# A change to a kernel

A Trainium2 kernel in raw Bass. Each change is traced through the code before it is run; then its result is given, and at the end why.

## The reference

~~~python
import numpy as np
import jax
import jax.numpy as jnp
def _softmax(x, axis=-1):
    return jax.nn.softmax(x, axis=axis)
def _gelu(x):
    return jax.nn.gelu(x, approximate=True)
def _silu(x):
    return jax.nn.silu(x)
def _sigmoid(x):
    return jax.nn.sigmoid(x)
def _layernorm(x, axis=-1, eps=1e-5):
    m = jnp.mean(x, axis=axis, keepdims=True)
    v = jnp.var(x, axis=axis, keepdims=True)
    return (x - m) / jnp.sqrt(v + eps)
def _scatter_add(tgt, idx, src, axis=0):
    return tgt.at[idx].add(src)
def _segment_sum(src, seg, n):
    return jax.ops.segment_sum(src, seg, n)
kernel_name = 'mk_adj_preln_d1_adj_128_438da9'
def setup_inputs(seed: int = 0):
    np.random.seed(seed)
    _w = jnp.asarray
    def _rec_inputs():
        import jax
        import jax.numpy as jnp
        _gk = jax.random.key(seed)
        x = 0.0002279 + 0.9999 * jax.random.normal(jax.random.fold_in(_gk, 1), (8192, 128), jnp.float32)
        _a = jax.random.bernoulli(jax.random.fold_in(_gk, 2), 0.000488281, (8192, 8192))
        adj = _a.astype(jnp.int32)
        return x, adj
    x, adj = _rec_inputs()
    def _L0_gnn_setup():
        import jax, jax.numpy as jnp
        import numpy as np
        N, D = (8192, 128)
        key = jax.random.key(seed)
        k1, k2, k3 = jax.random.split(key, 3)
        adj = jax.random.randint(k1, (N, N), 0, 2, dtype=jnp.int32)
        emb = jax.random.normal(k2, (N, D), dtype=jnp.float32)
        attn = jax.random.normal(k3, (2 * D, 1), dtype=jnp.float32)
        return {'adj': adj, 'emb': emb, 'attn': attn}
    _L0_gnn_all = _L0_gnn_setup()
    _L0_gnn_in = {k: v for k, v in _L0_gnn_all.items() if k in ('attn', )}
    del _L0_gnn_all
    return {
        "x": x,
        "adj": adj,
        "L0_gnn_attn": _L0_gnn_in["attn"],
    }
def reference(x, adj, L0_gnn_attn):
    import jax
    import jax.numpy as jnp
    def _L0_gnn_ref(adj, emb, attn):
        import jax, jax.numpy as jnp
        import numpy as np
        N, D = (8192, 128)
        d = emb.shape[1]
        s_i = emb @ attn[:d]
        s_j = emb @ attn[d:]
        e = jax.nn.leaky_relu(s_i + s_j.T, negative_slope=0.2)
        neg_inf = jnp.float32(-1000000000.0)
        e = e + jnp.where(adj > 0, jnp.float32(0.0), neg_inf)
        alpha = jax.nn.softmax(e, axis=1)
        return alpha @ emb
    h = jnp.maximum(_layernorm(x, axis=-1), 0.0)
    x = x + _L0_gnn_ref(adj, h, L0_gnn_attn)
    return x
_drawn_inputs = setup_inputs
def setup_inputs(seed=0):
    import zlib
    import numpy as np
    out = dict(_drawn_inputs(seed))
    spreads = {}
    factors = {}
    for name, (base, spread) in spreads.items():
        noise = np.random.default_rng([zlib.crc32(name.encode()), seed]).standard_normal(out[name].shape)
        drawn = base * np.exp(spread * noise) if base else spread * noise
        out[name] = jnp.asarray(drawn.astype(out[name].dtype))
    for name, factor in factors.items():
        out[name] = (out[name] * factor).astype(out[name].dtype)
    return out
~~~

## The kernel

This version passes the check below. Parts that the changes do not touch are left out, as marked.

~~~python
import concourse.bass as bass
from concourse import mybir
from contextlib import ExitStack
def graph_attention_kernel(nc: bass.Bass, x: bass.AP, adj: bass.AP, attn: bass.AP, out: bass.AP):
    fp32, bf16, i32, fp8 = mybir.dt.float32, mybir.dt.bfloat16, mybir.dt.int32, mybir.dt.float8e3
    ALU = mybir.AluOpType
    ACT = mybir.ActivationFunctionType
    AX = mybir.AxisListType
    ds = bass.ds
    P = 128
    N, D = x.shape
    TILES = N // P
    PAIRS = TILES // 2
    HALF = N // 2
    CHUNKS = 8
    WORDS = N // CHUNKS
    BANK = 512
# ... lines 18 to 21 left out
    CODES = CAND * CHUNKS
# ... lines 23 to 27 left out
    LOW = -34
# ... lines 29 to 34 left out
    COLS = D + 4
    ONE, SJ, SI, ROW = D, D + 1, D + 2, D + 3
# ... lines 37 to 49 stand in the diff
    EPS = 1e-5
    CALM = 31.99
    XC = 4
    XT = TILES // XC
    RING = 3
    IDS = 4
# ... lines 56 to 58 left out
    LONE = 4
# ... lines 60 to 62 left out
    LONE_CAP = (64, 16)
# ... lines 64 to 77 left out
    with ctx:
        def sb(name, shape, dt):
            return ctx.enter_context(nc.sbuf_tensor(name, shape, dt))
        def pb(name, shape, dt):
            return ctx.enter_context(nc.psum_tensor(name, shape, dt))
        def sem(name):
            return ctx.enter_context(nc.semaphore(name))
        adj_ring = sb("adj_ring", [P, HALVES, HALF], i32)
        sign_ring = sb("sign_ring", [P, 4, HALF], fp8)
        h_all = sb("h_all", [P, TILES, COLS], fp32)
# ... lines 88 to 94 stand in the diff
        most = sb("most", [P, 1], fp32)
# ... lines 96 to 100 left out
        before = sb("before", [P, P], bf16)
# ... lines 102 to 107 stand in the diff
        floor = sb("floor", [P, 4, OWN], fp32)
# ... lines 109 to 133 left out
        key = sb("key", [P, TILES], fp32)
# ... lines 135 to 142 left out
        total = sb("total", [P, 2], fp32)
# ... lines 144 to 149 stand in the diff
        power_m = sb("power_m", [P, DEEP], i32)
        offset_m = sb("offset_m", [P, DEEP], fp32)
        id_m = sb("id_m", [P, DEEP], i32)
        si_m = sb("si_m", [P, 1], fp32)
        no_row_m = sb("no_row_m", [P, 1], fp32)
        row_m = sb("row_m", [P, 2], i32)
        score_m = sb("score_m", [P, DEEP], fp32)
        valid_m = sb("valid_m", [P, DEEP], fp32)
        leaky_m = sb("leaky_m", [P, DEEP], fp32)
# ... lines 159 to 169 stand in the diff
        over, crowded, in_list, spilled, severe_1, severe_no = (
# ... lines 171 to 176 left out
        rest_m = codes_flat[:, CODES:2 * CODES]
        taken = [0]
        def end(size, dt):
            at = taken[0]
# ... lines 181 to 190 left out
        def early(size, dt):
            at = early_taken[0]
# ... lines 193 to 231 left out
        rank = pb("rank", [P, BANK], fp32)
        listing = pb("listing", [P, BANK], fp32)
        far_t = words[0][:, 0:DW]
        far_u = words[1][:, 0:DW]
# ... lines 236 to 241 stand in the diff
        lone_spread = [rank[:, 448:448 + LONE_CAP[0]], words[0][:, BANK:BANK + LONE_CAP[1]]]
        lone_sum = [rank[0:LONE_CAP[0], 260:260 + ONE + 1], words[2][0:LONE_CAP[1], BANK:BANK + ONE + 1]]
        x_in = [sem(f"x_in{i}") for i in range(XC)]
# ... lines 245 to 250 stand in the diff
        setup = sem("setup")
# ... lines 252 to 274 left out
        flags_ready = sem("flags_ready")
        ranked = sem("ranked")
# ... lines 277 to 289 left out
        find_m = sem("find_m")
        id_m_ready = sem("id_m_ready")
# ... lines 292 to 300 stand in the diff
        lone_here_ready = [sem(f"lone_here_ready{b}") for b in range(2)]
# ... lines 302 to 315 left out
        sizes_ready = sem("sizes_ready")
# ... lines 317 to 339 left out
        FLAG = 6
# ... lines 341 to 348 stand in the diff
        LONE_IDS = 6
        FAR_STEPS = 11
        MIXES = {p: [p - 2] for p in range(2, PAIRS)}
        block = ctx.enter_context(nc.Block())
        @block.sync
        def _(sp):
# ... lines 355 to 392 left out
            sp.wait_ge(stored_m, 16 * SEGS)
# ... lines 394 to 396 left out
        def _(pool):
            nc.gpsimd.memset(half_neg[:, :], -0.5)
            nc.gpsimd.memset(eps[:, :], EPS)
            nc.gpsimd.memset(ones[:, :], 1.0)
# ... lines 401 to 406 stand in the diff
            nc.gpsimd.iota(place[0:32, :], pattern=[[1, WORDS // 32], [0, 32]], base=0, channel_multiplier=0,
                           allow_small_or_imprecise_dtypes=True)
            nc.gpsimd.iota(place[32:64, :], pattern=[[0, WORDS // 32], [1, 32]], base=0, channel_multiplier=0,
                           allow_small_or_imprecise_dtypes=True).then_inc(consts, 1)
            pool.wait_ge(consts, 2)
            for d in range(DIGITS):
                nc.gpsimd.affine_select(out=pack_w[:, d, :], in_=pack_w[:, d, :], compare_op=ALU.not_equal,
                                        fill=2.0 ** -LOW * 8 ** d * WORDS, base=0, pattern=[[-1, P]],
                                        channel_multiplier=1)
            nc.gpsimd.affine_select(out=ident[:, :], in_=ident[:, :], compare_op=ALU.not_equal, fill=1.0,
                                    base=0, pattern=[[-1, P]], channel_multiplier=1)
# ... lines 418 to 429 stand in the diff
            nc.gpsimd.iota(row_far[:, :], pattern=[[1, TILES]], base=int(FAR), channel_multiplier=TILES,
                           allow_small_or_imprecise_dtypes=True)
            nc.gpsimd.iota(h_all[:, :, ROW], pattern=[[1, TILES]], base=1, channel_multiplier=TILES,
                           allow_small_or_imprecise_dtypes=True)
            nc.gpsimd.memset(near_m[:, :, :], 0.0)
            nc.gpsimd.memset(x_m[:, :], 0.0).then_inc(near_zeroed, 1)
            pool.wait_ge(near_zeroed, 2)
            nc.gpsimd.memset(fill[:, 0:1], float(WORDS // 2))
            nc.gpsimd.memset(fill[:, 2 * OWN:2 * OWN + 1], float(WORDS // 2))
            nc.gpsimd.memset(floor[:, 0, 0:1], -1.0)
            nc.gpsimd.memset(floor[:, 2, 0:1], -1.0)
            nc.gpsimd.memset(fresh[:, 0:1], NOTHING).then_inc(consts, 1)
            last = slice((XC - 1) * XT, TILES)
            pool.wait_ge(scaled, 2 * XC)
            for t in range((XC - 1) * XT, TILES):
                nc.gpsimd.tensor_scalar(h_all[:, t, 0:D], x_all[:, t, :], rstd[:, t:t + 1], shift[:, t:t + 1],
                                        ALU.mult, ALU.add).then_inc(pool_scaled, 1)
            pool.wait_ge(pool_scaled, XT)
            nc.gpsimd.tensor_scalar(h_all[:, last, 0:D], h_all[:, last, 0:D], 0.0, None, ALU.max).then_inc(h_last, 1)
# ... lines 449 to 458 left out
            def gather_pair(p, slots=range(SLOTS)):
# ... lines 460 to 465 left out
                for k in slots:
                    pool.indirect_dma_start(
                        out=near[:, p % RING, k, :], out_offset=None, in_=table,
                        in_offset=bass.IndirectOffsetOnAxis(ap=near_id[:, p % IDS, k:k + 1], axis=0),
                        bounds_check=last_code, oob_is_err=False).then_inc(near_in[p % RING], 16)
            def gather_m(m, slots):
                if slots[0] == 0:
                    pool.wait_ge(id_m_ready, m + 1)
                    if m > 0:
                        pool.wait_ge(mixed_m_ready, m)
                for k in slots:
                    pool.indirect_dma_start(
                        out=near_m[:, k, :], out_offset=None, in_=table,
                        in_offset=bass.IndirectOffsetOnAxis(ap=id_m[:, k:k + 1], axis=0),
# ... lines 480 to 495 stand in the diff
                pool.indirect_dma_start(
                    out=lone_x[b], out_offset=None, in_=x,
                    in_offset=bass.IndirectOffsetOnAxis(ap=lone_id[b][:, 0:1], axis=0),
                    bounds_check=last_row, oob_is_err=False).then_inc(lone_x_in[b], 16)
            def store_lone(b):
                pool.wait_ge(lone_out_ready[b], 1)
                for e in range(2):
                    pool.wait_ge(stored[e], 16 * (((EARLY, PAIRS)[b] + 1 - e) // 2))
                pool.indirect_dma_start(
                    out=out, out_offset=bass.IndirectOffsetOnAxis(ap=lone_id[b][:, 0:1], axis=0),
# ... lines 506 to 512 stand in the diff
                else:
# ... lines 514 to 517 left out
                m = p // SEG - 1
                if m >= 0 and p % SEG < len(DEEP_PARTS):
# ... lines 520 to 525 stand in the diff
            tiles = pool.value_load(far_tiles[0:1, 0:1], min_val=1, max_val=TILES)
            parts = pool.value_load(far_parts[0:1, 0:1], min_val=1, max_val=DC)
            for e in range(2):
                pool.wait_ge(stored[e], 16 * PAIRS // 2)
# ... lines 530 to 542 left out
        def _(act):
            act.wait_ge(consts, 1)
            def sign_tile(t, halves=(0, 1)):
                for h in halves:
# ... lines 547 to 551 left out
                    nc.scalar.activation(bytes_of, adj_ring[:, n % HALVES, :].rearrange("p (d r i) -> p d r i", r=2, i=WORDS),
                                         ACT.Sign, bias=half_neg[:, :], saturate=False,
                                         accum_out=degree[:, t, h:h + 1]).then_inc(signed, 1)
# ... lines 555 to 558 left out
            def relu_quarter(c):
                act.wait_ge(scaled, 2 * c + 2)
                for t in range(c * XT, (c + 1) * XT):
                    nc.scalar.activation(h_all[:, t, 0:D], x_all[:, t, :], ACT.Relu,
                                         bias=shift[:, t:t + 1], scale=rstd[:, t:t + 1]).then_inc(h_ready, 1)
            def exp_pair(g):
                act.wait_ge(below_ready, g + 1)
# ... lines 566 to 573 stand in the diff
                if i >= 2:
# ... lines 575 to 578 left out
            def close_pair(g):
                act.wait_ge(closing_ready, g - BODY + 1)
# ... lines 581 to 596 left out
            def exp_lone(b, c):
                part = lone_p[b][c % len(lone_p[b])]
                act.wait_ge(lone_masked[b], c + 1)
                nc.scalar.activation(part, part, ACT.Exp).then_inc(lone_exp[b], 1)
# ... lines 601 to 604 left out
                    exp_lone(0, c)
# ... lines 606 to 615 stand in the diff
            act.wait_ge(signed, 4 * PAIRS)
            write_diagonals(BODY)
            exp_pair(BODY + 1)
            close_pair(BODY)
            write_diagonals(BODY + 1)
            exp_lone(LAST, 0)
            close_pair(BODY + 1)
            store_pair(BODY + 1)
# ... lines 624 to 629 stand in the diff
            tiles = act.value_load(far_tiles[0:1, 0:1], min_val=1, max_val=TILES)
            parts = act.value_load(far_parts[0:1, 0:1], min_val=1, max_val=DC)
            with act.Fori(0, tiles) as t:
                with act.Fori(0, parts) as c:
                    act.wait_ge(far_neg_ready, DC * t + c + 1)
                    act.sem_inc(act_passed, 1)
                    nc.scalar.activation(far_p, far_masked, ACT.Exp, bias=far_neg[:, :]).then_inc(far_exp, 1)
                    nc.scalar.activation(far_scale[:, :], far_old[:, :], ACT.Exp, bias=far_neg[:, :]) \
                        .then_inc(far_exp, 1)
# ... lines 639 to 645 stand in the diff
            def stats_quarter(c):
# ... lines 647 to 653 left out
                nc.vector.tensor_tensor(gap[:, cs], stats[:, cs, 1], stats[:, cs, 4], ALU.subtract).then_inc(setup, 1)
# ... lines 655 to 686 left out
            def max_tile(t):
# ... lines 688 to 691 left out
                for q in range(QUARTERS):
                    last = nc.vector.max(out=cand[:, p % 2, t % 2, 8 * q:8 * q + 8],
# ... lines 694 to 817 left out
            def flag_pair(p):
# ... lines 819 to 846 left out
                nc.vector.tensor_tensor(prior[:, p % 2, 1:2], prior[:, p % 2, 0:1], flag[:, p % 2, 0:1], ALU.add) \
                    .then_inc(flags_ready, 1)
            def key_pair(p):
                ts = slice(2 * p, 2 * p + 2)
                dve.wait_ge(ranked, p + 1)
# ... lines 852 to 854 left out
                for a in range(2):
                    nc.vector.tensor_scalar(one_hot[:, p % 2, a, :], entry[:, :], key[:, 2 * p + a:2 * p + a + 1],
                                            None, ALU.is_equal).then_inc(hot_ready, 1)
            def mark_severe():
                dve.wait_ge(keyed, PAIRS)
                nc.vector.tensor_scalar(over[:, :], excess[:, :], 0.0, None, ALU.is_gt).then_inc(sizing, 1)
                nc.vector.tensor_scalar(in_list[:, :], key[:, :], 0.0, None, ALU.is_lt).then_inc(sizing, 1)
                nc.vector.memset(far_run, 0.0).then_inc(sizing, 1)
# ... lines 863 to 869 stand in the diff
                nc.vector.tensor_tensor(severe_1[:, :], crowded[:, :], lost, ALU.max).then_inc(sizing, 1)
                dve.wait_ge(sizing, 6)
                nc.vector.tensor_tensor(severe[:, :], severe_1[:, :], spilled[:, :], ALU.max).then_inc(severe_ready, 1)
                dve.wait_ge(severe_ready, 1)
                nc.vector.scalar_tensor_tensor(far_rows[:, :], severe[:, :], -FAR, row_far[:, :], ALU.mult, ALU.add) \
                    .then_inc(sizing, 1)
            def size_loop():
# ... lines 877 to 880 left out
                nc.vector.tensor_reduce(last_no[:, :], severe_no[:, :], AX.X, ALU.max).then_inc(sizing, 1)
# ... lines 882 to 924 left out
            def add_pair(g, ks):
# ... lines 926 to 931 left out
                for k in ks:
                    for a in range(2):
                        slot = k if a == 0 else own + k if k < OWN else SLOTS - 1 - k
                        acc = x_all[:, 2 * g + a, :]
                        if k > 0:
                            dve.wait_ge(mixing, m + done - 1)
                        ins = nc.vector.scalar_tensor_tensor(
# ... lines 939 to 956 left out
            def find_deep(m):
# ... lines 958 to 961 left out
                nc.vector.tensor_copy(cand_m[:, :], listing[:, 0:CAND]).then_inc(find_m, 1)
                nc.vector.tensor_copy(si_m[:, :], listing[:, CAND:CAND + 1]).then_inc(find_m, 1)
                nc.vector.tensor_scalar(no_row_m[:, :], listing[:, CAND + 1:REC], 0.5, FAR, ALU.is_lt, ALU.mult) \
                    .then_inc(find_m, 1)
                dve.wait_ge(find_m, f + 3)
                nc.vector.scalar_tensor_tensor(row_m[:, m % 2:m % 2 + 1], listing[:, CAND + 1:REC], -1.0, no_row_m[:, :],
                                               ALU.add, ALU.add).then_inc(find_m, 1)
                nc.vector.tensor_tensor(
                    codes_m[:, :, :], cand_m[:, :].unsqueeze(2).broadcast_to([P, CAND, CHUNKS]),
                    code_mask[:, :].unsqueeze(1).broadcast_to([P, CAND, CHUNKS]), ALU.bitwise_and) \
                    .then_inc(find_m, 1)
                dve.wait_ge(find_m, f + 5)
                flat = codes_m[:, :, :].rearrange("p w c -> p (w c)")
                nc.vector.max(out=best_m[:, 0:8], in_=flat).then_inc(find_m, 1)
                dve.wait_ge(find_m, f + 6)
# ... lines 977 to 983 stand in the diff
                nc.vector.tensor_scalar(power_m[:, :], best_m[:, :].bitcast(i32), EXPONENT, None,
                                        ALU.bitwise_and).then_inc(find_m, 1)
                dve.wait_ge(find_m, f + 10)
                nc.vector.scalar_tensor_tensor(absent_m[:, :], unused_m[:, :], 1.0, best_m[:, :], ALU.add, ALU.add) \
                    .then_inc(find_m, 1)
                nc.vector.tensor_scalar(chunk_m[:, :], power_m[:, :], 2.0 / 3 / 2 ** MANTISSA, -2.0 / 3 * FIRST,
                                        ALU.mult, ALU.add).then_inc(find_m, 1)
                dve.wait_ge(find_m, f + 12)
                nc.vector.scalar_tensor_tensor(offset_m[:, :], chunk_m[:, :], float(WORDS),
                                               power_m[:, :].bitcast(fp32), ALU.mult, ALU.subtract).then_inc(find_m, 1)
                dve.wait_ge(find_m, f + 13)
                nc.vector.tensor_tensor(id_m[:, :], offset_m[:, :], absent_m[:, :], ALU.add).then_inc(id_m_ready, 1)
            def score_deep(m):
                s = SCORE_M * m
                dve.wait_ge(near_m_in, 16 * DEEP * (m + 1))
                nc.vector.tensor_scalar(score_m[:, :], near_m[:, :, SJ], si_m[:, 0:1], None, ALU.add) \
                    .then_inc(scoring_m, 1)
                dve.wait_ge(scoring_m, s + 1)
                nc.vector.scalar_tensor_tensor(valid_m[:, :], unused_m[:, :], NOTHING, score_m[:, :],
                                               ALU.mult, ALU.add).then_inc(scoring_m, 1)
                dve.wait_ge(scoring_m, s + 2)
# ... lines 1005 to 1039 stand in the diff
                dve.wait_ge(bounds_ready, 5)
# ... lines 1041 to 1054 left out
            def lone_compact(b):
# ... lines 1056 to 1060 left out
                form = [P, LONE, widths[b]]
# ... lines 1062 to 1107 left out
            def lone_part(b, c):
                lt = TILES // LONE_PARTS[b]
                ts = slice(c * lt, (c + 1) * lt)
                form = [P, lt, LONE_CAP[b]]
# ... lines 1112 to 1125 left out
            def lone_add(c):
                n = LONE_MARK + LONE_HOT + LONE_IDS
                acc = lone_acc[0:LONE_CAP[0], :]
# ... lines 1129 to 1174 left out
            nc.vector.tensor_reduce(extreme[:, 0:1], h_all[:, :, SJ], AX.X, ALU.max).then_inc(extreme_ready, 1)
            nc.vector.tensor_reduce(extreme[:, 1:2], h_all[:, :, SJ], AX.X, ALU.min, negate=True) \
                .then_inc(extreme_ready, 1)
            dve.wait_ge(h_summed, 1)
            dve.wait_ge(near_zeroed, 2)
            nc.vector.memset(mean_row[:, D:COLS], 0.0).then_inc(h_mean_ready, 1)
            nc.vector.tensor_scalar(mean_row[:, 0:D], listing[0:1, 0:D], 1.0 / N, None, ALU.mult) \
                .then_inc(h_mean_ready, 1)
            dve.wait_ge(consts, 4)
            max_tile(0)
            dve.wait_ge(extreme_turned, 1)
            nc.vector.tensor_reduce(extreme_t[:, :], rank[0:2, 0:P], AX.X, ALU.max).then_inc(extreme_t_ready, 1)
# ... lines 1187 to 1193 left out
            nc.vector.tensor_copy(top_sj[:, :], rank[:, 128:129]).then_inc(bounds_ready, 1)
# ... lines 1195 to 1201 left out
            for p in range(1, PAIRS):
                mixes = MIXES.get(p, [])
                m = p // SEG - 1
# ... lines 1205 to 1210 stand in the diff
                if p == PAIRS - 1:
                    find_row_a()
                if m >= 0 and p % SEG == DEEP_MIX:
                    score_deep(m)
# ... lines 1215 to 1224 stand in the diff
                    for g in mixes:
# ... lines 1226 to 1228 left out
                    find_row_b()
# ... lines 1230 to 1235 stand in the diff
                    score_pair(BODY + 1)
                    lone_mark(LAST)
                    key_pair(p)
                    weigh_pair(BODY + 1)
                    lone_compact(LAST)
                    find_deep(SEGS - 1)
# ... lines 1242 to 1250 left out
                lone_close(p)
# ... lines 1252 to 1257 stand in the diff
            dve.wait_ge(sizing, SIZING)
            with dve.Fori(0, tiles) as t:
                with dve.Fori(0, parts) as c:
# ... lines 1261 to 1290 left out
                    nc.vector.tensor_reduce(far_part[:, :], far_masked, AX.X, ALU.max).then_inc(far_step, 1)
# ... lines 1292 to 1302 left out
                    nc.vector.reciprocal(far_inv[:, :], far_acc[:, ONE:ONE + 1]).then_inc(far_step, 1)
                    step(11)
                    dve.wait_ge(far_x_in, 16 * DC * t + 16 * c + 16)
# ... lines 1306 to 1313 stand in the diff
            pe.wait_ge(consts, 3)
            def sum_quarter(c):
# ... lines 1316 to 1319 left out
                for t in range(c * XT, (c + 1) * XT):
                    last = nc.tensor.matmul(listing[0:1, 0:D], h_all[:, t, ONE:ONE + 1], h_all[:, t, 0:D],
                                            start=(t == 0), stop=(t == TILES - 1))
                if c == XC - 1:
                    last.then_inc(h_summed, 1)
            def pack_tile(t):
                at = words[t % 3]
# ... lines 1327 to 1331 left out
                for d in range(DIGITS):
# ... lines 1333 to 1337 left out
                    for k in range(BANKS):
                        last = nc.tensor.matmul(at[:, k * BANK:(k + 1) * BANK], pack_w[:, d, :],
                                                twins[:, o + k * BANK:o + (k + 1) * BANK],
# ... lines 1341 to 1349 stand in the diff
                    pe.wait_ge(lone[0], LONE_MARK + LONE_HOT)
                if p >= FIRST_STEP:
                    pe.wait_ge(lone_id_ready[0], 1)
# ... lines 1353 to 1358 stand in the diff
                pe.wait_ge(hot_ready, 2 * p + 2)
                if p % SEG == 0 and p > 0:
                    pe.wait_ge(find_m, FIND_M * (p // SEG))
                for a in range(2):
# ... lines 1363 to 1368 stand in the diff
                pe.wait_ge(near_in[g % RING], 16 * SLOTS * (g // RING) + 16 * SLOTS)
                for a in rows:
                    at = closing[i][:, a * D:(a + 1) * D]
                    nc.tensor.matmul(at, ident[:, :], x_all[:, 2 * g + a, :], start=True, stop=False)
                    for k in range(own):
                        slot = k if a == 0 else own + k if k < OWN else SLOTS - 1 - k
                        pe.wait_ge(diagonal_ready, 4 * OWN * i + a * own + k + 1)
                        last = nc.tensor.matmul(at, diagonal[:, i % 2, a * own + k, :], near[:, g % RING, slot, 0:D],
                                                start=False, stop=(k == own - 1))
                if rows[-1] == 1:
                    last.then_inc(closing_ready, 1)
            def lone_ranks(b):
# ... lines 1381 to 1383 left out
                for k in range(1, LONE):
                    last = nc.tensor.matmul(lone_rank[b][:, k:LONE], ones[:, :], lone_here[b][:, 0:LONE - k],
                                            start=False, stop=(k == LONE - 1))
                last.then_inc(lone_ranked[b], 1)
            def lone_spreads(b):
# ... lines 1389 to 1393 left out
                for k in range(LONE):
                    last = nc.tensor.matmul(lone_rec[b], lone_hot[b][:, k, :], lone_top[b][:, k:k + 1],
                                            start=(k == 0), stop=(k == LONE - 1))
                last.then_inc(lone_spread_out[b], 1)
            def lone_matmuls(b, c):
# ... lines 1399 to 1408 left out
                for k in range(lt):
                    last = nc.tensor.matmul(lone_sum[b], part[:, k * e:(k + 1) * e], h_all[:, c * lt + k, 0:ONE + 1],
# ... lines 1411 to 1420 left out
            nc.tensor.transpose(rank[0:2, 0:P], extreme[:, :], ident[:, :]).then_inc(extreme_turned, 1)
# ... lines 1422 to 1426 left out
            rank_pair(0)
# ... lines 1428 to 1430 left out
            for p in range(2, PAIRS):
# ... lines 1432 to 1440 stand in the diff
                    list_pair(p - 1)
# ... lines 1442 to 1453 left out
            pe.wait_ge(keyed, PAIRS)
            lone_ranks(LAST)
            list_pair(PAIRS - 1)
            mix_pair(BODY, (1,))
            lone_spreads(LAST)
            mix_pair(BODY + 1)
            pe.wait_ge(severe_ready, 1)
# ... lines 1461 to 1467 stand in the diff
            parts = pe.value_load(far_parts[0:1, 0:1], min_val=1, max_val=DC)
            with pe.Fori(0, tiles) as t:
                with pe.Fori(0, parts) as c:
                    pe.wait_ge(far_own_ready, DC * t + c + 1)
                    pe.sem_inc(pe_passed, 1)
                    for k in range(DB):
                        last = nc.tensor.transpose(far_t[:, k * P:(k + 1) * P],
                                                   far_sj[:, k:k + 1].broadcast_to([P, P]), ident[:, :])
                    last.then_inc(far_spread, 1)
                    pe.wait_ge(far_exp, 2 * DC * t + 2 * c + 2)
                    pe.sem_inc(pe_passed, 1)
                    for k in range(DB):
                        last = nc.tensor.transpose(far_u[:, k * P:(k + 1) * P], far_p[:, k * P:(k + 1) * P],
# ... lines 1481 to 1484 left out
                    for k in range(DB):
                        last = nc.tensor.matmul(
# ... lines 1487 to 1510 left out
~~~

## The check

Each version is built for the chip and then run in the instruction-level simulator with its race detector on. The run must end, and the outputs must be finite and agree with the reference within bounds. A version can fail by a data race, a semaphore race, a deadlock, NaN or inf, wrong values, a read of memory that it has not written, or a refusal by the build. The simulator fills memory that was never written with NaN and refuses most reads of bytes that still belong to an earlier tile.

## Change 1, to the kernel above

~~~diff
--- before.py
+++ after.py
@@ -37,13 +37,14 @@
     REC = CAND + 2
     SLOTS = 12
     OWN = 4
-    SEG = 8
+    SEG = 4
     SEGS = PAIRS // SEG
-    DEEP = 16
+    PLACES = P // 2
+    DEEP = 8
     CLOSING = 3
     BODY = PAIRS - CLOSING
-    DEEP_PARTS = (4, 4, 4, 4)
-    DEEP_MIX = 6
+    DEEP_PARTS = (4, 4)
+    DEEP_MIX = 2
     FAR = float(2 * N)
     MASKED = -1.0e9
     NOTHING = -1.0e30
@@ -88,7 +89,8 @@
         x_all = sb("x_all", [P, TILES, D], fp32)
         near = sb("near", [P, RING, SLOTS, COLS], fp32)
         near_m = sb("near_m", [P, DEEP, COLS], fp32)
-        mixed_m = sb("mixed_m", [P, 2, D], fp32)
+        mixed_m = sb("mixed_m", [PLACES, D], fp32)
+        spread_m = sb("spread_m", [P, DEEP, PLACES], fp32)
         x_m = sb("x_m", [P, D], fp32)
         extreme = sb("extreme", [P, 2], fp32)
         extreme_t = sb("extreme_t", [2, 1], fp32)
@@ -102,6 +104,8 @@
         ones = sb("ones", [P, P], bf16)
         prior = sb("prior", [P, 2, 2], bf16)
         ident = sb("ident", [P, P], fp32)
+        swap = sb("swap", [P, P], fp32)
+        fold = sb("fold", [P, PLACES], fp32)
         entry = sb("entry", [P, P], fp32)
         code_mask = sb("code_mask", [P, CHUNKS], i32)
         fill = sb("fill", [P, SLOTS], fp32)
@@ -144,6 +148,7 @@
         inv = sb("inv", [P, 2], fp32)
         cand_m = sb("cand_m", [P, CAND], i32)
         best_m = sb("best_m", [P, DEEP], fp32)
+        peak_m = sb("peak_m", [P, 1], fp32)
         unused_m = sb("unused_m", [P, DEEP], fp32)
         chunk_m = sb("chunk_m", [P, DEEP], i32)
         absent_m = sb("absent_m", [P, DEEP], fp32)
@@ -159,11 +164,9 @@
         top_m = sb("top_m", [P, 1], fp32)
         below_m = sb("below_m", [P, DEEP], fp32)
         weight_m = sb("weight_m", [P, DEEP], fp32)
-        total_m = sb("total_m", [P, 1], fp32)
         inv_m = sb("inv_m", [P, 1], fp32)
-        weight_nm = sb("weight_nm", [P, DEEP], fp32)
         severe = sb("severe", [P, TILES], bf16)
-        attn_b = mixed_m[:, :, :].rearrange("p a d -> p (a d)")
+        attn_b = spread_m[:, :, :].rearrange("p k e -> p (k e)")[:, 0:2 * D]
         mean_row = near_m[0:1, DEEP - 1, :]
         hot_flat = one_hot[:, :, :, :].rearrange("p e a k -> p (e a k)")
         stats = hot_flat[:, 0:6 * TILES].rearrange("p (t k) -> p t k", k=6)
@@ -236,6 +239,8 @@
         far_sum = words[2][:, 0:ONE + 1]
         closing = [words[(TILES - 3 + i) % 3][:, 0:2 * D] for i in range(CLOSING)]
         place_at = rank[:, 256:258]
+        other_m = rank[:, 400:401]
+        sum_m = rank[0:PLACES, 78:78 + ONE + 1]
         lone_total = rank[:, TILES:TILES + 8]
         lone_rank = [rank[:, 72:72 + LONE], words[1][:, BANK:BANK + LONE]]
         lone_rec = [rank[0:LONE_CAP[0], 76:77], words[1][0:LONE_CAP[1], BANK + 16:BANK + 17]]
@@ -245,6 +250,7 @@
         attn_in = sem("attn_in")
         adj_in = [sem(f"adj_in{i}") for i in range(HALVES)]
         consts = sem("consts")
+        consts_m = sem("consts_m")
         near_zeroed = sem("near_zeroed")
         ones_ready = sem("ones_ready")
         stat_done = sem("stat_done")
@@ -292,9 +298,14 @@
         x_m_in = sem("x_m_in")
         near_m_in = sem("near_m_in")
         scoring_m = sem("scoring_m")
+        top_m_ready = sem("top_m_ready")
+        swapped_m = sem("swapped_m")
         below_m_ready = sem("below_m_ready")
+        spread_m_ready = sem("spread_m_ready")
+        summed_m = sem("summed_m")
         weight_m_ready = sem("weight_m_ready")
-        mixing_m = sem("mixing_m")
+        peak_m_ready = sem("peak_m_ready")
+        inv_m_ready = sem("inv_m_ready")
         mixed_m_ready = sem("mixed_m_ready")
         stored_m = sem("stored_m")
         lone = [sem(f"lone{b}") for b in range(2)]
@@ -341,8 +352,7 @@
         SCORE = 6
         MIX = 18
         FIND_M = 13
-        SCORE_M = 4
-        MIX_M = 19
+        SCORE_M = 3
         SIZING = 11
         LONE_MARK = 6
         LONE_HOT = 8
@@ -401,6 +411,8 @@
             nc.gpsimd.memset(pack_w[:, :, :], 0.0)
             nc.gpsimd.memset(place[:, :], 0.0)
             nc.gpsimd.memset(ident[:, :], 0.0)
+            nc.gpsimd.memset(swap[:, :], 0.0)
+            nc.gpsimd.memset(fold[:, :], 0.0)
             nc.gpsimd.memset(place_w[:, :], UNIT).then_inc(consts, 1)
             pool.wait_ge(consts, 1)
             nc.gpsimd.memset(place_w[32:64, :], UNIT / 32)
@@ -418,12 +430,20 @@
             nc.gpsimd.affine_select(out=before[:, :], in_=ones[:, :], compare_op=ALU.is_gt, fill=0.0,
                                     base=0, pattern=[[1, P]], channel_multiplier=-1).then_inc(consts, 1)
             nc.gpsimd.memset(near[:, :, :, :], 0.0).then_inc(near_zeroed, 1)
+            for at in (-PLACES, PLACES):
+                nc.gpsimd.affine_select(out=swap[:, :], in_=swap[:, :], compare_op=ALU.not_equal, fill=1.0,
+                                        base=at, pattern=[[-1, P]], channel_multiplier=1).then_inc(consts_m, 1)
+                pool.wait_ge(consts_m, 1 if at < 0 else 3)
+                nc.gpsimd.affine_select(out=fold[:, :], in_=fold[:, :], compare_op=ALU.not_equal, fill=1.0,
+                                        base=min(at, 0), pattern=[[-1, PLACES]],
+                                        channel_multiplier=1).then_inc(consts_m, 1)
+                pool.wait_ge(consts_m, 2 if at < 0 else 4)
             for c in range(CHUNKS):
                 nc.gpsimd.memset(code_mask[:, c:c + 1], 2 ** SHIFTS[c] * WORDS + WORDS - 1)
             nc.gpsimd.memset(fill[:, :], SKIP)
             nc.gpsimd.memset(floor[:, :, :], EMPTY)
             nc.gpsimd.memset(fresh[:, :], 0.0)
-            nc.gpsimd.iota(entry[:, :], pattern=[[1, P]], base=-int(FAR), channel_multiplier=0,
+            nc.gpsimd.iota(entry[:, :], pattern=[[0, 2], [1, PLACES]], base=-int(FAR), channel_multiplier=0,
                            allow_small_or_imprecise_dtypes=True)
             nc.gpsimd.iota(tile_no[:, :], pattern=[[1, TILES]], base=1, channel_multiplier=0,
                            allow_small_or_imprecise_dtypes=True)
@@ -480,16 +500,16 @@
                         bounds_check=last_code, oob_is_err=False).then_inc(near_m_in, 16)
                 if slots[-1] == DEEP - 1:
                     pool.indirect_dma_start(
-                        out=x_m[:, :], out_offset=None, in_=x,
-                        in_offset=bass.IndirectOffsetOnAxis(ap=row_m[:, m % 2:m % 2 + 1], axis=0),
+                        out=x_m[0:PLACES, :], out_offset=None, in_=x,
+                        in_offset=bass.IndirectOffsetOnAxis(ap=row_m[0:PLACES, m % 2:m % 2 + 1], axis=0),
                         bounds_check=last_row, oob_is_err=False).then_inc(x_m_in, 16)
             def store_m(m):
                 pool.wait_ge(mixed_m_ready, m + 1)
                 for e in range(2):
                     pool.wait_ge(stored[e], 16 * (m + 1) * SEG // 2)
                 pool.indirect_dma_start(
-                    out=out, out_offset=bass.IndirectOffsetOnAxis(ap=row_m[:, m % 2:m % 2 + 1], axis=0),
-                    in_=mixed_m[:, 0, :], in_offset=None,
+                    out=out, out_offset=bass.IndirectOffsetOnAxis(ap=row_m[0:PLACES, m % 2:m % 2 + 1], axis=0),
+                    in_=mixed_m[:, :], in_offset=None,
                     bounds_check=last_row, oob_is_err=False).then_inc(stored_m, 16)
             def load_lone(b):
                 pool.wait_ge(lone_id_ready[b], 1)
@@ -506,7 +526,7 @@
                     in_=lone_out[b], in_offset=None,
                     bounds_check=last_row, oob_is_err=False).then_inc(lone_stored[b], 16)
             for p in range(PAIRS):
-                if p >= SEG and p % SEG == DEEP_MIX:
+                if p >= SEG and p % SEG == DEEP_MIX + 1 and p < PAIRS - 1:
                     store_m(p // SEG - 1)
                 if p < PAIRS - 1:
                     gather_pair(p)
@@ -520,6 +540,7 @@
                     at = sum(DEEP_PARTS[:p % SEG])
                     gather_m(m, range(at, at + DEEP_PARTS[p % SEG]))
             gather_m(SEGS - 1, range(0, DEEP))
+            store_m(SEGS - 2)
             load_lone(LAST)
             store_lone(0)
             pool.wait_ge(sizes_ready, 2)
@@ -566,8 +587,7 @@
                 nc.scalar.activation(weight[:, g % 2, :], below[:, g % 2, :], ACT.Exp).then_inc(weight_ready, 1)
             def exp_m(m):
                 act.wait_ge(below_m_ready, m + 1)
-                nc.scalar.activation(weight_m[:, :], below_m[:, :], ACT.Exp, accum_out=total_m[:, :]) \
-                    .then_inc(weight_m_ready, 1)
+                nc.scalar.activation(weight_m[:, :], below_m[:, :], ACT.Exp).then_inc(weight_m_ready, 1)
             def write_diagonals(g):
                 i = g - BODY
                 act.wait_ge(weight_d_ready, i + 1)
@@ -606,10 +626,10 @@
             for p in range(1, PAIRS):
                 sign_tile(2 * p, (0,))
                 exp_step(p - 1)
+                if p > SEG and p % SEG == DEEP_MIX + 1:
+                    exp_m(p // SEG - 1)
                 sign_tile(2 * p, (1,))
                 sign_tile(2 * p + 1, (0,))
-                if p >= SEG and p % SEG == DEEP_MIX:
-                    exp_m(p // SEG - 1)
                 if p == PAIRS - 1:
                     exp_step(PAIRS - 1)
                 sign_tile(2 * p + 1, (1,))
@@ -624,6 +644,7 @@
             exp_pair(BODY + 2)
             exp_lone(LAST, 1)
             write_diagonals(BODY + 2)
+            exp_m(SEGS - 1)
             close_pair(BODY + 2)
             store_pair(BODY + 2)
             act.wait_ge(sizes_ready, 2)
@@ -639,7 +660,6 @@
                     act.wait_ge(far_turned, DC * t + c + 1)
                     act.sem_inc(act_passed, 1)
                     nc.scalar.activation(far_pt, far_u, ACT.Copy).then_inc(far_pt_ready, 1)
-            exp_m(SEGS - 1)
         @block.vector
         def _(dve):
             nc.vector.memset(h_all[:, :, ONE:ONE + 1], 1.0).then_inc(ones_ready, 1)
@@ -863,7 +883,7 @@
                 dve.wait_ge(sizing, 3)
                 nc.vector.scalar_tensor_tensor(crowded[:, :], listable[:, :], 0.0, over[:, :], ALU.is_ge, ALU.mult) \
                     .then_inc(sizing, 1)
-                nc.vector.scalar_tensor_tensor(spilled[:, :], key[:, :], P - FAR, in_list[:, :], ALU.is_ge, ALU.mult) \
+                nc.vector.scalar_tensor_tensor(spilled[:, :], key[:, :], PLACES - FAR, in_list[:, :], ALU.is_ge, ALU.mult) \
                     .then_inc(sizing, 1)
                 dve.wait_ge(sizing, 5)
                 dve.wait_ge(lone[LAST], LONE_MARK + LONE_HOT)
@@ -977,7 +997,7 @@
                 nc.vector.match_replace(out=rest_m[:, :], in_to_replace=best_m[:, 0:8], in_values=flat,
                                         imm_value=0.0).then_inc(find_m, 1)
                 dve.wait_ge(find_m, f + 7)
-                nc.vector.max(out=best_m[:, 8:16], in_=rest_m[:, :]).then_inc(find_m, 1)
+                nc.vector.max(out=best_m[PLACES:P, :], in_=rest_m[PLACES:P, :]).then_inc(find_m, 1)
                 dve.wait_ge(find_m, f + 8)
                 nc.vector.tensor_scalar(unused_m[:, :], best_m[:, :], EMPTY, SKIP, ALU.is_lt, ALU.mult) \
                     .then_inc(find_m, 1)
@@ -1005,35 +1025,29 @@
                 nc.vector.scalar_tensor_tensor(leaky_m[:, :], valid_m[:, :], 0.2, valid_m[:, :], ALU.mult, ALU.max) \
                     .then_inc(scoring_m, 1)
                 dve.wait_ge(scoring_m, s + 3)
-                nc.vector.tensor_reduce(top_m[:, :], leaky_m[:, :], AX.X, ALU.max).then_inc(scoring_m, 1)
-                dve.wait_ge(scoring_m, s + 4)
-                nc.vector.tensor_scalar(below_m[:, :], leaky_m[:, :], top_m[:, 0:1], None, ALU.subtract) \
+                nc.vector.tensor_reduce(top_m[:, :], leaky_m[:, :], AX.X, ALU.max).then_inc(top_m_ready, 1)
+            def lower_deep(m):
+                dve.wait_ge(swapped_m, m + 1)
+                nc.vector.tensor_tensor(peak_m[:, :], top_m[:, :], other_m, ALU.max).then_inc(peak_m_ready, 1)
+                dve.wait_ge(peak_m_ready, m + 1)
+                nc.vector.tensor_scalar(below_m[:, :], leaky_m[:, :], peak_m[:, 0:1], None, ALU.subtract) \
                     .then_inc(below_m_ready, 1)
-            def add_deep(m):
-                s = MIX_M * m
+            def spread_deep(m):
                 dve.wait_ge(weight_m_ready, m + 1)
-                nc.vector.reciprocal(inv_m[:, :], total_m[:, :]).then_inc(mixing_m, 1)
-                dve.wait_ge(mixing_m, s + 1)
-                nc.vector.tensor_scalar(weight_nm[:, :], weight_m[:, :], inv_m[:, 0:1], None, ALU.mult) \
-                    .then_inc(mixing_m, 1)
-                dve.wait_ge(mixing_m, s + 2)
+                dve.wait_ge(consts_m, 4)
+                form = [P, DEEP, PLACES]
+                nc.vector.tensor_tensor(spread_m[:, :, :], fold[:, :].unsqueeze(1).broadcast_to(form),
+                                        weight_m[:, :].unsqueeze(2).broadcast_to(form), ALU.mult) \
+                    .then_inc(spread_m_ready, 1)
+            def end_deep(m):
+                dve.wait_ge(summed_m, m + 1)
+                nc.vector.reciprocal(inv_m[0:PLACES, :], sum_m[:, ONE:ONE + 1]).then_inc(inv_m_ready, 1)
+                dve.wait_ge(inv_m_ready, m + 1)
+                dve.wait_ge(x_m_in, 16 * m + 16)
                 if m > 0:
                     dve.wait_ge(stored_m, 16 * m)
-                for k in range(DEEP):
-                    acc = mixed_m[:, k % 2, :]
-                    if k < 2:
-                        ins = nc.vector.tensor_scalar(acc, near_m[:, k, 0:D], weight_nm[:, k:k + 1], None, ALU.mult)
-                    else:
-                        dve.wait_ge(mixing_m, s + 1 + k)
-                        ins = nc.vector.scalar_tensor_tensor(
-                            acc, near_m[:, k, 0:D], weight_nm[:, k:k + 1], acc, ALU.mult, ALU.add)
-                    ins.then_inc(mixing_m, 1)
-                dve.wait_ge(mixing_m, s + 2 + DEEP - 1)
-                dve.wait_ge(x_m_in, 16 * m + 16)
-                nc.vector.tensor_tensor(mixed_m[:, 0, :], mixed_m[:, 0, :], x_m[:, :], ALU.add).then_inc(mixing_m, 1)
-                dve.wait_ge(mixing_m, s + MIX_M)
-                nc.vector.tensor_tensor(mixed_m[:, 0, :], mixed_m[:, 0, :], mixed_m[:, 1, :], ALU.add) \
-                    .then_inc(mixed_m_ready, 1)
+                nc.vector.scalar_tensor_tensor(mixed_m[:, :], sum_m[:, 0:D], inv_m[0:PLACES, 0:1], x_m[0:PLACES, :],
+                                               ALU.mult, ALU.add).then_inc(mixed_m_ready, 1)
             def lone_mark(b):
                 ts = LONE_TILES[b]
                 dve.wait_ge(flags_ready, ts.stop // 2)
@@ -1205,6 +1219,7 @@
                 lone_begin(p)
                 if p == PAIRS - 1:
                     weigh_pair(BODY)
+                    end_deep(m)
                 max_tile(2 * p)
                 if p in (1, PAIRS - 1):
                     key_pair(p - 1)
@@ -1215,10 +1230,13 @@
                 for g in mixes:
                     if g < BODY:
                         score_pair(g)
-                if m >= 0 and p % SEG == DEEP_MIX:
-                    add_deep(m)
+                if m >= 0 and p % SEG == DEEP_MIX + 1 and p < PAIRS - 1:
+                    end_deep(m)
                 max_tile(2 * p + 1)
                 if 1 < p < PAIRS - 1:
+                    dve.wait_ge(ranked, p)
+                    if m >= 0 and p % SEG == DEEP_MIX:
+                        lower_deep(m)
                     key_pair(p - 1)
                 if p < PAIRS - 1:
                     find_pair(p)
@@ -1230,6 +1248,8 @@
                 flag_pair(p)
                 if p == PAIRS - 2:
                     score_pair(BODY)
+                if m >= 0 and p % SEG == DEEP_MIX:
+                    spread_deep(m)
                 if m >= 0 and p % SEG == 0:
                     find_deep(m)
                 if p == PAIRS - 1:
@@ -1252,6 +1272,9 @@
             score_pair(BODY + 2)
             lone_part(LAST, 1)
             weigh_pair(BODY + 2)
+            score_deep(SEGS - 1)
+            lower_deep(SEGS - 1)
+            spread_deep(SEGS - 1)
             dve.wait_ge(sizes_ready, 2)
             tiles = dve.value_load(far_tiles[0:1, 0:1], min_val=1, max_val=TILES)
             parts = dve.value_load(far_parts[0:1, 0:1], min_val=1, max_val=DC)
@@ -1306,8 +1329,7 @@
                     dve.sem_inc(dve_passed, 1)
                     nc.vector.scalar_tensor_tensor(far_out, far_acc[:, 0:D], far_inv[:, 0:1], far_x,
                                                    ALU.mult, ALU.add).then_inc(far_out_ready, 1)
-            score_deep(SEGS - 1)
-            add_deep(SEGS - 1)
+            end_deep(SEGS - 1)
             lone_end(LAST)
         @block.tensor
         def _(pe):
@@ -1341,9 +1363,7 @@
                                                 start=False, stop=(d == DIGITS - 1))
                     if d % (DIGITS // 2) == DIGITS // 2 - 1:
                         last.then_inc(packed, 1)
-            def rank_pair(p):
-                e = p % 2
-                pe.wait_ge(flags_ready, p + 1)
+            def wait_rank_bank(p):
                 if p > 0:
                     pe.wait_ge(keyed, p)
                 if p >= FIRST_STEP - 1:
@@ -1353,6 +1373,12 @@
                     pe.wait_ge(lone[0], LONE_MARK + LONE_HOT + LONE_IDS)
                 if 0 <= p - FIRST_STEP - 2 < SUMS:
                     pe.wait_ge(lone[0], LONE_MARK + LONE_HOT + LONE_IDS + p - FIRST_STEP - 1)
+            def rank_pair(p):
+                e = p % 2
+                pe.wait_ge(flags_ready, p + 1)
+                wait_rank_bank(p)
+                if p > SEG and p % SEG == DEEP_MIX:
+                    pe.wait_ge(mixed_m_ready, p // SEG)
                 nc.tensor.matmul(place_at, before[:, :], flag[:, e, :], start=True, stop=False)
                 nc.tensor.matmul(place_at, ones[:, :], prior[:, e, :], start=False, stop=True).then_inc(ranked, 1)
             def list_pair(p):
@@ -1363,6 +1389,17 @@
                     last = nc.tensor.matmul(listing[:, 0:REC], one_hot[:, p % 2, a, :], cand[:, p % 2, a, :],
                                             start=(p % SEG == 0 and a == 0), stop=(p % SEG == SEG - 1 and a == 1))
                 last.then_inc(listed, 1)
+            def swap_deep(m):
+                pe.wait_ge(consts_m, 4)
+                pe.wait_ge(top_m_ready, m + 1)
+                nc.tensor.matmul(other_m, swap[:, :], top_m[:, :], start=True, stop=True).then_inc(swapped_m, 1)
+            def mix_deep(m):
+                pe.wait_ge(spread_m_ready, m + 1)
+                pe.wait_ge(near_m_in, 16 * DEEP * (m + 1))
+                for k in range(DEEP):
+                    last = nc.tensor.matmul(sum_m, spread_m[:, k, :], near_m[:, k, 0:ONE + 1],
+                                            start=(k == 0), stop=(k == DEEP - 1))
+                last.then_inc(summed_m, 1)
             def mix_pair(g, rows=(0, 1)):
                 i = g - BODY
                 own = 2 * OWN
@@ -1432,9 +1469,15 @@
                 pack_tile(2 * p)
                 if p > 2:
                     list_pair(p - 2)
+                if p > SEG and p % SEG == DEEP_MIX + 1:
+                    wait_rank_bank(p - 1)
+                    mix_deep(p // SEG - 1)
                 if p == PAIRS - 1:
                     rank_pair(p - 1)
                 pack_tile(2 * p + 1)
+                if p > SEG and p % SEG == DEEP_MIX:
+                    wait_rank_bank(p - 1)
+                    swap_deep(p // SEG - 1)
                 if p < PAIRS - 1:
                     rank_pair(p - 1)
                 else:
@@ -1461,7 +1504,11 @@
             nc.tensor.matmul(rank[:, 0:TILES], ones[:, :], severe[:, :], start=True, stop=True) \
                 .then_inc(severe_counted, 1)
             lone_matmuls(LAST, 0)
-            mix_pair(BODY + 2)
+            mix_pair(BODY + 2, (0,))
+            pe.wait_ge(sizes_ready, 1)
+            swap_deep(SEGS - 1)
+            mix_pair(BODY + 2, (1,))
+            mix_deep(SEGS - 1)
             pe.wait_ge(pair_mixed, PAIRS)
             pe.wait_ge(sizes_ready, 2)
             tiles = pe.value_load(far_tiles[0:1, 0:1], min_val=1, max_val=TILES)
~~~

### Trace

1. Hunks in order.
- Constants: SEG 8→4 (SEGS=8, PAIRS=32), PLACES=64, DEEP 16→8, DEEP_PARTS (4,4), DEEP_MIX 2.
- Buffers: mixed_m [64,128]; new spread_m [128,8,64], swap, fold, peak_m; total_m and weight_nm go; attn_b aliases spread_m.
- PSUM: other_m = rank column 400, sum_m = rank[0:64, 78:207].
- Semaphores: consts_m, top_m_ready, swapped_m, spread_m_ready, summed_m, peak_m_ready and inv_m_ready come; mixing_m goes. SCORE_M=3.
- Pool: builds swap and fold; entry repeats 0..63 twice; x gather and store use 64 partitions; store_m moves to p%4==3, and store_m(6) to the tail.
- ACT: exp_m moves, without accum_out.
- DVE: second max only on partitions 64..127; lower_deep, spread_deep and end_deep replace add_deep.
- PE: wait_rank_bank, swap_deep, mix_deep; tail reordered.

2. Constants on Pool. at=-64 fills swap where col=p-64 (consts_m 1), then fold with base -64 (2). at=64 fills swap where col=p+64 (3), then fold with base 0 (4). The waits 1, 2, 3, 4 match. The memsets precede consts, and `pool.wait_ge(consts, 2)` stands before the loop. swap exchanges the halves and fold sums them.

3. Are both halves of a record listed? entry is `[[0, 2], [1, PLACES]]`, so a key 5-FAR lights columns 5 and 69. Listing rows 5 and 69 receive the same record. Keys of 64 and up light nothing and become severe through `PLACES - FAR`. In find_deep, max writes best_m on all partitions, match_replace fills rest_m, and the second max replaces partitions 64..127 by candidates 9 to 16. Input and output both start at partition 64. find_m still counts 13.

4. Scoring counts: scoring_m rises by 3 (score, valid, leaky) and the reduce raises top_m_ready. SCORE_M=3 agrees. PE waits for top_m_ready m+1; DVE waits for swapped_m m+1. peak is the same maximum in both halves, provided every top is finite.

5. Rank bank, first trip p=6. PE does pack_tile(13), then wait_rank_bank(5) (keyed 5), swap_deep(0), rank_pair(5). DVE has `dve.wait_ge(ranked, p)` before lower_deep, so PE's two writes have ended when DVE reads column 400. The next rank write needs keyed 6, which key_pair(5) gives after the peak read was waited for. The PSUM page of the Trainium skill makes the bank, not the column, the unit of collision, and this ordering keeps to it.

6. p=7: PE does pack_tile(14), list_pair(5), wait_rank_bank(6) (keyed 6) and mix_deep(0) into columns 78..206. DVE's end_deep(0) reads them after summed_m 1. rank_pair(6) follows with `pe.wait_ge(mixed_m_ready, p // SEG)` = 1. The matmul starts clear bits of the whole bank, but each group here is issued without another start between, and old data in other columns stays. Lone columns 72..76 and 260..388 are disjoint. The lone waits are those of rank_pair(6), taken earlier; their DVE side is partly left out.

7. Does spread_deep(0) at DVE p=6 deadlock with ACT's exp_m(0) at p=7? ACT first does sign_tile(14,(0,)), whose ring slot needs pack_tile(12), then exp_step(6), whose work comes from score_pair(4) in DVE p=6, already done. Neither waits for anything after spread_deep among the printed lines. At p=30 the partner is exp_m(6) at p=31, and score_pair(BODY) precedes spread_deep. DVE p=31 runs end_deep(6) before max_tile(62); PE reaches mix_deep(6) after pack_tile(62), and rank_pair(30) waits for mixed_m_ready 7. No cycle.

8. Reuse. gather_m(1) waits for mixed_m_ready 1, after the readers of near_m and x_m. find_deep(2) overwrites row_m column 0 after end_deep(1) waited for stored_m 16, so store_m(0) is complete. mixed_m is overwritten only after stored_m 16*m. spread_m is rewritten only after end_deep waited for the previous summed_m. store_m(0) at Pool p=7 needs end_deep(0), whose gathers were issued at p=4 and 5. store_m(6) precedes the last store; the call for m=7 is in lines left out.

9. Tail. PE takes mix row 0, sizes_ready 1, swap_deep(7), row 1, mix_deep(7). ACT writes the BODY+2 diagonals before exp_m(7), so row 1 is not starved. DVE scores, lowers and spreads before its Fori; end_deep(7) reads afterwards. Far matmuls use words where printed. The cycle closes. What sizes_ready 1 covers in size_loop is left out.

10. Operands. sum_m is one PSUM input beside SBUF inv_m and x_m in the scalar_tensor_tensor; reciprocal has one PSUM input. spread_deep has two SBUF inputs from partition 0. near_m shrinks by 4224 bytes, more than spread_m, swap and fold add.

11. What does end_deep divide by in places that hold no record? The removed code used total_m, the accumulated exps; with all scores equal that is 16. The new divisor is `sum_m[:, ONE:ONE + 1]`, the sum of weight × near_m[..., ONE]. In segment 0 an empty listing row gives best 0, unused SKIP, and apparently an id past last_code, so its gather is skipped. near_m there still holds `memset(near_m[:, :, :], 0.0)`, and mean_row puts 0 in D:COLS also. Each weight is exp(0)=1, so the sum is 16×0=0.

12. Are there empty places? Degree averages 4. If rows above about eight neighbours are listed, some twenty of 1024 fill segment 0's 64 places, so most are empty. `nc.vector.reciprocal(inv_m[0:PLACES, :], ...)` then takes 1/0 = inf, and the next instruction forms 0×inf = NaN in mixed_m. Those rows carry no_row_m = FAR, so `bounds_check=last_row` keeps them out of out. The non-finite values arise on the way on every schedule.

13. Step 4's proviso: NOTHING × SKIP stays finite only for SKIP below about 3e8; SKIP is in left-out lines. The code's finite NOTHING and its zeroed x_m and near_m suggest that every operand is meant to be finite.

14. Weighing: orders, counts and tail close on the printed lines. The one certain irregularity is the zero divisor at end_deep(0). It never reaches out, so it fails only if the check looks at values on the way. Forecast: inf, then NaN, is reported at the first end_deep; if only outputs are examined, the version should pass.

Verdict before the run: it produces NaN or inf (chance of passing: 50 in 100).

### Result

The version produced NaN or inf.

~~~text
NonfiniteError: inv_m has 16 nonfinite elements, 25%
~~~

## Trying a fix

Steps 11 and 12 of the trace found this fault. The message's `inv_m` is the output of the reciprocal in `end_deep`; its 16 elements are 25% of the 64 places. A repair must bound the divisor at its reading, whatever the unused places of `near_m` hold.

~~~diff
--- before.py
+++ after.py
@@ -1042,6 +1042,9 @@
             def end_deep(m):
                 dve.wait_ge(summed_m, m + 1)
-                nc.vector.reciprocal(inv_m[0:PLACES, :], sum_m[:, ONE:ONE + 1]).then_inc(inv_m_ready, 1)
-                dve.wait_ge(inv_m_ready, m + 1)
+                nc.vector.tensor_scalar(inv_m[0:PLACES, :], sum_m[:, ONE:ONE + 1], 0.5, None, ALU.max) \
+                    .then_inc(inv_m_ready, 1)
+                dve.wait_ge(inv_m_ready, 2 * m + 1)
+                nc.vector.reciprocal(inv_m[0:PLACES, :], inv_m[0:PLACES, :]).then_inc(inv_m_ready, 1)
+                dve.wait_ge(inv_m_ready, 2 * m + 2)
                 dve.wait_ge(x_m_in, 16 * m + 16)
                 if m > 0:
~~~

A listed record has a peak weight of exp(0)=1 and a one in column `ONE`, so its divisor is at least 1 and stays unchanged. An empty place whose sum is 0 gets 0.5, hence inverse 2 and a finite product. `inv_m_ready` now rises twice per segment, matched by both waits. No space is added. The main risk is a second fault in the later segments or in the tail, where the printed code is incomplete. Chance of passing: 80 in 100.

The patched version passed the check.

The run confirms that the finite divisor ends the report and that the outputs agree; no chip ran it. The patch removes the zero divisor at the cost of one Vector instruction and one wait per segment. By the code it changes nothing that reaches `out`: the divisors of listed records stay as they were, and the rows of empty places are not stored. "A repair must bound the divisor at its reading" is too strong: a nonzero initial fill of column `ONE` in `near_m` would also do. That gathered rows carry a one there rests on the left-out filling of the table.

## Why change 1 failed

The deciding rule, that an intermediate such as `inv_m`, which the next instruction takes as an operand, must be finite here, comes from the message. Before the change, `total_m` summed the weights alone, so a skipped gather could not bring the divisor to zero.

By the code a chip would not be harmed: the inf stays in its own partition, `no_row_m` adds FAR to that row's index, and `bounds_check=last_row` with `oob_is_err=False` drops the store. No chip run shows this.

The trace in hindsight. The verdict was right. Step 11 decided it, by following the divisor to the zeroed `near_m`. Step 12's count does not fit the message if segment 0 is the one reported: "so most are empty", yet 48 of the 64 places divided by a nonzero sum. The message names no segment. Steps 11 and 13 rested on left-out values of SKIP and the id bound. The result settles step 14's doubt: values on the way are examined.

To carry over. When a softmax divisor changes from a sum of weights to a matmul against a gathered column of ones, check what that column holds in places whose gather is skipped, starting with the buffer's initial fill.
